# A change to a kernel

A Trainium2 kernel in raw Bass. Each change is traced through the code before it is run; then its result is given, and at the end why.

## The inputs

From the reference program:

~~~python
kernel_name = 'mk_dlrm_tower_d1_rec_r8_38ba11'
~~~

The reference program's inputs, by name, type and shape:

~~~text
r_dense_proj: float32 [2048, 128]
ids: int32 [2048, 26]
tbl_0: float32 [1250, 128]
tbl_1: float32 [125000, 128]
tbl_2: float32 [12500, 128]
tbl_3: float32 [12500, 128]
tbl_4: float32 [1000, 128]
tbl_5: float32 [12500, 128]
tbl_6: float32 [1250, 128]
tbl_7: float32 [1250, 128]
tbl_8: float32 [1000, 128]
tbl_9: float32 [1250, 128]
tbl_10: float32 [1000, 128]
tbl_11: float32 [12500, 128]
tbl_12: float32 [1000, 128]
tbl_13: float32 [1000, 128]
tbl_14: float32 [1250, 128]
tbl_15: float32 [12500, 128]
tbl_16: float32 [1250, 128]
tbl_17: float32 [12500, 128]
tbl_18: float32 [1250, 128]
tbl_19: float32 [1250, 128]
tbl_20: float32 [12500, 128]
tbl_21: float32 [1000, 128]
tbl_22: float32 [12500, 128]
tbl_23: float32 [1250, 128]
tbl_24: float32 [1250, 128]
tbl_25: float32 [1000, 128]
W_top1: float32 [607, 512]
b_top1: float32 [512]
W_top2: float32 [512, 256]
b_top2: float32 [256]
W_top3: float32 [256, 1]
~~~

## The kernel

This version passes the check below.

~~~python
import concourse.bass as bass
from concourse import mybir
from contextlib import ExitStack
import numpy as np
N_TABLES = 26
N_MATRIX = 8
def lookup_order(sizes):
    smallest = sorted(range(len(sizes)), key=lambda f: (sizes[f], f))[:N_MATRIX]
    return [f for f in range(len(sizes)) if f not in smallest] + smallest
def pair_rows(first_row, order):
    vector = [0] + [1 + f for f in order]
    n_vec = len(vector)
    rows, cols = np.triu_indices(n_vec, k=1)
    place = np.zeros((n_vec, n_vec), dtype=np.int64)
    place[rows, cols] = np.arange(len(rows))
    place[cols, rows] = np.arange(len(rows))
    return np.array([first_row + place[vector[n], vector[(n + k) % n_vec]]
                     for n in range(n_vec) for k in range(1, n_vec // 2 + 1)])
def dlrm_tower(nc, dense, ids_gather, ids_matrix, gather_tables, matrix_tables,
               w1_dense, w1_pairs, w1_again, b1, w2, b2, w3, y):
    fp32 = mybir.dt.float32
    fp32r = mybir.dt.float32r
    ALU = mybir.AluOpType
    ACT = mybir.ActivationFunctionType
    P = 128
    B, D = dense.shape
    NGT = len(gather_tables)
    NMT = len(matrix_tables)
    NT_ = 1 + NGT
    NV = NT_ + NMT
    PITCH = 32
    KD = NV // 2
    NC = 3
    KP = NV * KD // NC
    Q = 32
    NQ = P // Q
    U = 2
    UB = U * P
    TURNS = B // UB
    G4 = 4
    NG = -(-NT_ // G4)
    MG = -(-NMT // 2)
    KV = 125
    CV = [t.shape[0] // KV for t in matrix_tables]
    RING = 3
    EARLY = RING
    H1 = w1_dense.shape[1]
    H2 = w2.shape[1]
    C1, C2 = H1 // P, H2 // P
    assert all(t.shape[0] % KV == 0 for t in matrix_tables)
    groups = [list(range(g * G4, min(NT_, (g + 1) * G4))) for g in range(NG)]
    gathers = [len([v for v in g if v > 0]) for g in groups]
    ctx = ExitStack()
    with ctx:
        def sb(name, shape, dt=fp32):
            return ctx.enter_context(nc.sbuf_tensor(name, shape, dt))
        def pb(name, shape):
            return ctx.enter_context(nc.psum_tensor(name, shape, fp32))
        def sem(name):
            return ctx.enter_context(nc.semaphore(name))
        index = [sb(f"index{u}", [P, NGT], mybir.dt.int32) for u in range(U)]
        rows = [sb(f"rows{u}", [P, NT_ * D]) for u in range(U)]
        vecs = [sb(f"vecs{u}", [D, P, NV]) for u in range(U)]
        ids_early = sb("ids_early", [KV, EARLY, UB], mybir.dt.int32)
        ids_late = sb("ids_late", [KV, NMT - EARLY, UB], mybir.dt.int32)
        row_no = sb("row_no", [KV, 1], mybir.dt.int32)
        row_nof = sb("row_nof", [KV, 1])
        select = [sb(f"select{i}", [KV, max(CV[i::RING]), UB], fp32r) for i in range(RING)]
        staged = sb("staged", [P, 2 * max(CV) * D])
        RAW = max(CV) * D
        raw_at = [staged[0:KV, 0:RAW], staged[0:KV, RAW:2 * RAW],
                  rows[1][0:KV, D:D + CV[2] * D], rows[1][0:KV, D + CV[2] * D:D + (CV[2] + CV[3]) * D]]
        RAW_OF = [0, 1, 2, 3] + [m % 2 for m in range(4, NMT)]
        def table_raw(m):
            return raw_at[RAW_OF[m]][:, 0:CV[m] * D].rearrange("p (c d) -> p c d", d=D)
        table_hi = [sb(f"table_hi{m}", [KV, CV[m], D], fp32r) for m in range(NMT)]
        table_lo = [sb(f"table_lo{m}", [KV, CV[m], D], fp32r) for m in range(NMT)]
        GRAM = (NV + KD) * PITCH
        gram_b = sb("gram_b", [P, U * GRAM])
        assert C1 * UB + C2 * UB + U * NV * KD <= 2 * max(CV) * D
        h1_t = staged[:, 0:C1 * UB].rearrange("p (c b) -> p c b", b=UB)
        h2_t = staged[:, C1 * UB:(C1 + C2) * UB].rearrange("p (c b) -> p c b", b=UB)
        pairs_b = [staged[:, (C1 + C2) * UB + u * NV * KD:(C1 + C2) * UB + (u + 1) * NV * KD]
                   for u in range(U)]
        pairs_hi = sb("pairs_hi", [KP, NC, UB], fp32r)
        pairs_lo = sb("pairs_lo", [KP, NC, UB], fp32r)
        dense_hi = sb("dense_hi", [D, UB], fp32r)
        dense_lo = sb("dense_lo", [D, UB], fp32r)
        h1_hi = sb("h1_hi", [P, C1, UB], fp32r)
        h1_lo = sb("h1_lo", [P, C1, UB], fp32r)
        y_row = sb("y_row", [1, UB])
        ident = sb("ident", [P, P])
        w1d = sb("w1d", [D, H1])
        w1e = sb("w1e", [D, H1])
        assert NC * H1 + C1 * H2 <= U * GRAM
        w1p = gram_b[0:KP, 0:NC * H1].rearrange("p (c n) -> p c n", n=H1)
        w2s = gram_b[:, NC * H1:NC * H1 + C1 * H2].rearrange("p (c n) -> p c n", n=H2)
        w1s_hi = sb("w1s_hi", [D, H1], fp32r)
        w1s_lo = sb("w1s_lo", [D, H1], fp32r)
        w1p_hi = sb("w1p_hi", [KP, NC, H1], fp32r)
        w1p_lo = sb("w1p_lo", [KP, NC, H1], fp32r)
        w2_hi = sb("w2_hi", [P, C1, H2], fp32r)
        w2_lo = sb("w2_lo", [P, C1, H2], fp32r)
        w3s = sb("w3s", [P, C2])
        b1s = sb("b1s", [P, C1])
        b2s = sb("b2s", [P, C2])
        vec_ps = [pb(f"vec_ps{i}", [P, 512]) for i in range(3)]
        gram_ps = pb("gram_ps", [P, Q * PITCH])
        pair_ps = vec_ps[2]
        h1_ps = pb("h1_ps", [P, C1, UB])
        h2_ps = pb("h2_ps", [P, C2, UB])
        index_in = [sem(f"index_in{u}") for u in range(U)]
        dense_in = [sem(f"dense_in{u}") for u in range(U)]
        early_in = sem("early_in")
        late_in = sem("late_in")
        table_in = [sem(f"table_in{i}") for i in range(4)]
        gathered = [[sem(f"gathered{u}_{g}") for g in range(NG)] for u in range(U)]
        tiles_begun = sem("tiles_begun")
        weights_in = sem("weights_in")
        ident_zero = sem("ident_zero")
        ident_ready = sem("ident_ready")
        row_no_made = sem("row_no_made")
        row_no_ready = sem("row_no_ready")
        hi_ready = sem("hi_ready")
        lo_ready = sem("lo_ready")
        w1_summed = sem("w1_summed")
        weights_hi = sem("weights_hi")
        weights_lo = sem("weights_lo")
        ids_ahead = sem("ids_ahead")
        gram_cleared = sem("gram_cleared")
        selected = sem("selected")
        looked_up = sem("looked_up")
        looked_kept = sem("looked_kept")
        vec_made = sem("vec_made")
        kept_act = sem("kept_act")
        kept_dve = sem("kept_dve")
        gram_made = sem("gram_made")
        gram_kept = sem("gram_kept")
        pairs_picked = sem("pairs_picked")
        pairs_made = sem("pairs_made")
        pairs_high = sem("pairs_high")
        pairs_low = sem("pairs_low")
        dense_high = sem("dense_high")
        dense_low = sem("dense_low")
        h1_made = sem("h1_made")
        h1_kept = sem("h1_kept")
        h1_high = sem("h1_high")
        h1_low = sem("h1_low")
        h2_made = sem("h2_made")
        h2_kept = sem("h2_kept")
        y_made = sem("y_made")
        y_kept = sem("y_kept")
        y_out = sem("y_out")
        T_PER_TURN = U * NG
        LOOKED = [("M", g) for g in range(MG)]
        LOOKED_FIRST = LOOKED
        LOOKED_LATER = LOOKED[:2] + [("X", U - 1 - U)] + LOOKED[2:]
        T_FIRST = [("T", k) for k in range(NG)]
        T_SECOND = [("T", k) for k in range(NG, T_PER_TURN)]
        USUAL = LOOKED_LATER + T_FIRST + T_SECOND + [("X", 0)]
        IN_FIRST_TURN = LOOKED_FIRST + T_FIRST + T_SECOND + [("X", 0)]
        IN_LAST_TURN = LOOKED_LATER + T_FIRST + [("X", 0)] + T_SECOND + [("X", U - 1)]
        def bank_of(user):
            kind, n = user
            return {"M": n % 2, "T": n % 3, "X": 2}[kind]
        def by_act(k):
            return k % 2 == 0
        def groups_kept(engine_is_act, k):
            return len([i for i in range(k + 1) if by_act(i) == engine_is_act])
        PER_ACT = groups_kept(True, T_PER_TURN - 1)
        PER_DVE = groups_kept(False, T_PER_TURN - 1)
        def wait_emptied(pe, turn, user, turns_ago):
            kind, n = user
            if kind == "M":
                pe.wait_ge(looked_kept, turn * MG + (n + 1 - turns_ago * MG))
            elif kind == "X":
                pe.wait_ge(pairs_high, turn * U + (n + 1 - turns_ago * U))
                pe.wait_ge(pairs_low, turn * U + (n + 1 - turns_ago * U))
            elif by_act(n):
                pe.wait_ge(kept_act, turn * PER_ACT + (groups_kept(True, n) - turns_ago * PER_ACT))
            else:
                pe.wait_ge(kept_dve, turn * PER_DVE + (groups_kept(False, n) - turns_ago * PER_DVE))
        def wait_bank(pe, turn, user, first, last=False):
            users = IN_FIRST_TURN if first else IN_LAST_TURN if last else USUAL
            before = [x for x in users[:users.index(user)] if bank_of(x) == bank_of(user)]
            if before:
                wait_emptied(pe, turn, before[-1], 0)
            elif not first:
                wait_emptied(pe, turn, [x for x in USUAL if bank_of(x) == bank_of(user)][-1], 1)
        block = ctx.enter_context(nc.Block())
        ids_g = ids_gather.rearrange("(t p) f -> t p f", p=P)
        dense_rows = dense.rearrange("(t p) d -> t p d", p=P)
        y_rows = y.rearrange("(t b) o -> t o b", b=UB)
        ROUNDS = TURNS - 1 + U
        ALL = slice(0, UB)
        TILE = [slice(u * P, (u + 1) * P) for u in range(U)]
        ids_m = ids_matrix.rearrange("f (t b) -> t f b", b=UB)
        def on_all(turn, lo, hi):
            return ids_m[turn, lo:hi, :].rearrange("f (o b) -> o f b", o=1).broadcast_to([KV, hi - lo, UB])
        @block.sync
        def _(sp):
            for u in range(U):
                sp.dma_start(index[u][:, :], ids_g[u, :, :]).then_inc(index_in[u], 16)
            sp.dma_start(ids_early[:, :, :], on_all(0, 0, EARLY)).then_inc(early_in, 16)
            for m in range(NMT):
                if m >= 4:
                    sp.wait_ge(lo_ready, max(n for n in range(m) if RAW_OF[n] == RAW_OF[m]) + 1)
                sp.dma_start(table_raw(m),
                             matrix_tables[m].rearrange("(c k) d -> k c d", k=KV)).then_inc(table_in[RAW_OF[m]], 16)
                if m == 3:
                    sp.dma_start(ids_late[:, :, :], on_all(0, EARLY, NMT)).then_inc(late_in, 16)
                    for u in range(U):
                        sp.dma_start(rows[u][:, 0:D], dense_rows[u, :, :]).then_inc(dense_in[u], 16)
            with sp.Fori(1, TURNS) as i:
                sp.wait_ge(selected, (i - 1) * NMT + EARLY)
                sp.dma_start(ids_early[:, :, :], on_all(i, 0, EARLY)).then_inc(early_in, 16)
                sp.wait_ge(selected, i * NMT)
                sp.dma_start(ids_late[:, :, :], on_all(i, EARLY, NMT)).then_inc(late_in, 16)
                for u in range(U):
                    sp.wait_ge(vec_made, (i * U + (u - U + 1)) * NG)
                    sp.dma_start(index[u][:, :], ids_g[i * U + u, :, :]).then_inc(index_in[u], 16)
                    sp.dma_start(rows[u][:, 0:D], dense_rows[i * U + u, :, :]).then_inc(dense_in[u], 16)
        @block.gpsimd
        def _(pool):
            nc.gpsimd.iota(row_no[:, :], pattern=[[0, 1]], base=0, channel_multiplier=1).then_inc(row_no_made, 1)
            nc.gpsimd.memset(ident[:, :], 0.0).then_inc(ident_zero, 1)
            pool.wait_ge(ident_zero, 1)
            nc.gpsimd.affine_select(out=ident[:, :], in_=ident[:, :], compare_op=ALU.not_equal, fill=1.0, base=0,
                                    pattern=[[-1, P]], channel_multiplier=1).then_inc(ident_ready, 1)
            def gather_tile(turn, u, first):
                if not first:
                    pool.wait_ge(vec_made, (turn * U + (u - U + 1)) * NG)
                pool.wait_ge(index_in[u], (turn + 1) * 16)
                pool.sem_inc(tiles_begun, 1)
                for g in range(NG):
                    for v in groups[g]:
                        if v > 0:
                            nc.gpsimd.indirect_dma_start(
                                out=rows[u][:, v * D:(v + 1) * D], out_offset=None, in_=gather_tables[v - 1][:, :],
                                in_offset=bass.IndirectOffsetOnAxis(ap=index[u][:, v - 1:v], axis=0),
                            ).then_inc(gathered[u][g], 16)
            gather_tile(0, 0, True)
            pool.wait_ge(lo_ready, 4)
            gather_tile(0, 1, True)
            with pool.Fori(1, TURNS) as i:
                for u in range(U):
                    gather_tile(i, u, False)
        @block.tensor
        def _(pe):
            def look_up(turn, group, first):
                wait_bank(pe, turn, ("M", group), first)
                for m in range(2 * group, min(2 * group + 2, NMT)):
                    if first:
                        pe.wait_ge(hi_ready, m + 1)
                        pe.wait_ge(lo_ready, m + 1)
                    pe.wait_ge(selected, turn * NMT + (m + 1))
                    out = vec_ps[bank_of(("M", group))][:, (m % 2) * UB:(m % 2 + 1) * UB]
                    for c in range(CV[m]):
                        nc.tensor.matmul(out, table_hi[m][:, c, :], select[m % RING][:, c, :], start=c == 0, stop=False)
                        last = nc.tensor.matmul(out, table_lo[m][:, c, :], select[m % RING][:, c, :], start=False,
                                                stop=c == CV[m] - 1)
                    last.then_inc(looked_up, 1)
            def tile_vectors(turn, u, first, last_turn=False):
                for g in range(NG):
                    if g == 0:
                        pe.wait_ge(dense_in[u], (turn + 1) * 16)
                    pe.wait_ge(gathered[u][g], (turn + 1) * (16 * gathers[g]))
                    mine = ("T", u * NG + g)
                    wait_bank(pe, turn, mine, first, last_turn)
                    for k, v in enumerate(groups[g]):
                        last = nc.tensor.transpose(vec_ps[bank_of(mine)][:, k * P:(k + 1) * P],
                                                   rows[u][:, v * D:(v + 1) * D], ident[:, :])
                    last.then_inc(vec_made, 1)
            def tile_gram(turn, u, first):
                pe.wait_ge(kept_act, turn * PER_ACT + groups_kept(True, u * NG + NG - 1))
                pe.wait_ge(kept_dve, turn * PER_DVE + groups_kept(False, u * NG + NG - 1))
                pe.wait_ge(looked_kept, (turn + 1) * MG)
                if not (first and u == 0):
                    pe.wait_ge(gram_kept, turn * U + u)
                for j in range(Q):
                    for q in range(NQ):
                        mine = vecs[u][:, q * Q + j, :]
                        last = nc.tensor.matmul(gram_ps[q * Q:q * Q + NV, j * PITCH:j * PITCH + NV], mine, mine,
                                                start=True, stop=True)
                last.then_inc(gram_made, 1)
            def tile_pairs(turn, tile, first, last_turn=False):
                u = tile % U
                pe.wait_ge(pairs_picked, turn * U + (tile + 1))
                wait_bank(pe, turn, ("X", tile), first, last_turn)
                for c in range(NC):
                    last = nc.tensor.transpose(pair_ps[0:KP, c * P:(c + 1) * P], pairs_b[u][:, c * KP:(c + 1) * KP],
                                               ident[:, :])
                last.then_inc(pairs_made, 1)
            def products(out, w_hi, w_lo, x_hi, x_lo, start, stop):
                nc.tensor.matmul(out, w_hi, x_lo, start=start, stop=False)
                nc.tensor.matmul(out, w_lo, x_hi, start=False, stop=False)
                return nc.tensor.matmul(out, w_hi, x_hi, start=False, stop=stop)
            def layer1(rnd, cols, tiles, first):
                for part in (pairs_high, pairs_low, dense_high, dense_low):
                    pe.wait_ge(part, tiles)
                if not first:
                    pe.wait_ge(h1_kept, rnd * C1)
                for o in range(C1):
                    out, rows_o = h1_ps[:, o, cols], slice(o * P, (o + 1) * P)
                    products(out, w1s_hi[:, rows_o], w1s_lo[:, rows_o], dense_hi[:, cols], dense_lo[:, cols], True, False)
                    for c in range(NC):
                        last = products(out, w1p_hi[:, c, rows_o], w1p_lo[:, c, rows_o], pairs_hi[:, c, cols],
                                        pairs_lo[:, c, cols], False, c == NC - 1)
                    last.then_inc(h1_made, 1)
            def layer2(rnd, cols, first):
                if not first:
                    pe.wait_ge(y_kept, rnd)
                pe.wait_ge(h1_high, (rnd + 1) * (C1 // 2))
                pe.wait_ge(h1_low, (rnd + 1) * (C1 // 2))
                for o in range(C2):
                    rows_o = slice(o * P, (o + 1) * P)
                    for c in range(C1):
                        last = products(h2_ps[:, o, cols], w2_hi[:, c, rows_o], w2_lo[:, c, rows_o], h1_hi[:, c, cols],
                                        h1_lo[:, c, cols], c == 0, c == C1 - 1)
                    last.then_inc(h2_made, 1)
            def layer3(rnd, cols):
                pe.wait_ge(h2_kept, (rnd + 1) * C2)
                for c in range(C2):
                    last = nc.tensor.matmul(h2_ps[0:1, 0, cols], w3s[:, c:c + 1], h2_t[:, c, cols], start=c == 0,
                                            stop=c == C2 - 1)
                last.then_inc(y_made, 1)
            def turn_all(turn, before, first, second, last=False):
                for group in range(MG):
                    look_up(turn, group, first)
                    if group == 1 and not first:
                        tile_pairs(turn, -1, False)
                tile_vectors(turn, 0, first)
                if not first:
                    layer1(before, ALL, before * U + U, second)
                tile_gram(turn, 0, first)
                if not first:
                    layer2(before, ALL, second)
                if last:
                    tile_pairs(turn, 0, first, True)
                    layer3(before, ALL)
                    layer1(turn, TILE[0], turn * U + 1, False)
                    layer2(turn, TILE[0], False)
                    layer3(turn, TILE[0])
                    tile_vectors(turn, 1, first, True)
                else:
                    tile_vectors(turn, 1, first)
                    tile_pairs(turn, 0, first)
                    if not first:
                        layer3(before, ALL)
                tile_gram(turn, 1, first)
            pe.wait_ge(ident_ready, 1)
            pe.wait_ge(gram_cleared, 1)
            turn_all(0, None, True, False)
            pe.wait_ge(weights_hi, 3)
            pe.wait_ge(weights_lo, 3)
            turn_all(1, 0, False, True)
            with pe.Fori(2, TURNS - 1) as i:
                turn_all(i, i - 1, False, False)
            turn_all(TURNS - 1, TURNS - 2, False, False, last=True)
            tile_pairs(TURNS - 1, U - 1, False, True)
            layer1(ROUNDS - 1, TILE[1], TURNS * U, False)
            layer2(ROUNDS - 1, TILE[1], False)
            layer3(ROUNDS - 1, TILE[1])
        @block.scalar
        def _(act):
            def load_weights():
                act.dma_start(w1d[:, :], w1_dense[:, :]).then_inc(weights_in, 16)
                act.dma_start(w1e[:, :], w1_again[:, :]).then_inc(weights_in, 16)
                act.dma_start(w1p, w1_pairs.rearrange("(c k) n -> k c n", k=KP)).then_inc(weights_in, 16)
                act.dma_start(w2s, w2.rearrange("(c k) n -> k c n", k=P)).then_inc(weights_in, 16)
                with nc.allow_non_contiguous_dma(reason="small columns, once"):
                    act.dma_start(w3s[:, :], w3.rearrange("(c k) o -> k (c o)", k=P)).then_inc(weights_in, 16)
                    act.dma_start(b1s[:, :], b1.rearrange("(c k) -> k c", k=P)).then_inc(weights_in, 16)
                    act.dma_start(b2s[:, :], b2.rearrange("(c k) -> k c", k=P)).then_inc(weights_in, 16)
            def raise_table(m):
                act.wait_ge(table_in[RAW_OF[m]], RAW_OF[:m + 1].count(RAW_OF[m]) * 16)
                nc.scalar.copy(table_hi[m][:, :, :], table_raw(m)).then_inc(hi_ready, 1)
            def keep_looked_up(turn, group, first):
                n = min(2, NMT - 2 * group)
                act.wait_ge(looked_up, turn * NMT + (2 * group + n))
                if group == 0 and not first:
                    act.wait_ge(gram_made, turn * U)
                at = NT_ + 2 * group
                for u in range(U):
                    src = vec_ps[bank_of(("M", group))][:, 0:n * UB].rearrange("p (m u b) -> p u b m", u=U, b=P)
                    last = nc.scalar.copy(vecs[u][:, :, at:at + n], src[:, u])
                last.then_inc(looked_kept, 1)
            def keep_pairs(turn, u):
                act.wait_ge(pairs_made, turn * U + (u + 1))
                nc.scalar.copy(pairs_hi[:, :, TILE[u]],
                               pair_ps[0:KP, 0:NC * P].rearrange("p (c b) -> p c b", b=P)).then_inc(pairs_high, 1)
            def keep_vectors(turn, u):
                for g in range(NG):
                    k = u * NG + g
                    bank = vec_ps[bank_of(("T", k))]
                    if not by_act(k):
                        continue
                    act.wait_ge(vec_made, turn * (U * NG) + (u * NG + g + 1))
                    n = len(groups[g])
                    nc.scalar.copy(vecs[u][:, :, g * G4:g * G4 + n],
                                   bank[:, 0:n * P].rearrange("p (v b) -> p b v", b=P)).then_inc(kept_act, 1)
            def keep_dense(turn, u):
                act.wait_ge(kept_act, turn * PER_ACT + groups_kept(True, u * NG + NG - 1))
                act.wait_ge(kept_dve, turn * PER_DVE + groups_kept(False, u * NG + NG - 1))
                nc.scalar.copy(dense_hi[:, TILE[u]], vecs[u][:, :, 0]).then_inc(dense_high, 1)
            def relu1(rnd, cols, first):
                if not first:
                    act.wait_ge(h2_made, rnd * C2)
                for o in range(C1):
                    act.wait_ge(h1_made, rnd * C1 + (o // 2 * 2 + 2))
                    nc.scalar.activation(h1_t[:, o, cols], h1_ps[:, o, cols], ACT.Relu,
                                         bias=b1s[:, o:o + 1]).then_inc(h1_kept, 1)
                    if o % 2:
                        act.wait_ge(h1_kept, rnd * C1 + (o + 1))
                        nc.scalar.copy(h1_hi[:, o - 1:o + 1, cols], h1_t[:, o - 1:o + 1, cols]).then_inc(h1_high, 1)
            def relu2(rnd, cols, first):
                if not first:
                    act.wait_ge(y_made, rnd)
                act.wait_ge(h2_made, (rnd + 1) * C2)
                for o in range(C2):
                    nc.scalar.activation(h2_t[:, o, cols], h2_ps[:, o, cols], ACT.Relu,
                                         bias=b2s[:, o:o + 1]).then_inc(h2_kept, 1)
            def give_y(turn, rnd, cols, first):
                act.wait_ge(y_made, rnd + 1)
                if not first:
                    act.wait_ge(y_out, rnd * 16)
                nc.scalar.copy(y_row[:, cols], h2_ps[0:1, 0, cols]).then_inc(y_kept, 1)
                act.wait_ge(y_kept, rnd + 1)
                act.dma_start(y_rows[turn, :, cols], y_row[:, cols]).then_inc(y_out, 16)
            def turn_all(turn, before, first, second, last=False):
                for group in range(MG):
                    keep_looked_up(turn, group, first)
                    if first and group == 0:
                        for m in range(6, NMT):
                            raise_table(m)
                    if first and group == 1:
                        act.wait_ge(weights_in, 7 * 16)
                        nc.scalar.copy(w1p_hi[:, :, :], w1p).then_inc(weights_hi, 1)
                        nc.scalar.copy(w2_hi[:, :, :], w2s).then_inc(weights_hi, 1)
                    if group == 1 and not first:
                        keep_pairs(before, U - 1)
                if first:
                    act.wait_ge(w1_summed, 1)
                    nc.scalar.copy(w1s_hi[:, :], w1d[:, :]).then_inc(weights_hi, 1)
                keep_vectors(turn, 0)
                if not first:
                    relu1(before, ALL, second)
                keep_dense(turn, 0)
                if not first:
                    relu2(before, ALL, second)
                if last:
                    keep_pairs(turn, 0)
                    give_y(before, before, ALL, second)
                    relu1(turn, TILE[0], False)
                    relu2(turn, TILE[0], False)
                    give_y(turn, turn, TILE[0], False)
                    keep_vectors(turn, 1)
                    keep_dense(turn, 1)
                else:
                    keep_vectors(turn, 1)
                    keep_dense(turn, 1)
                    keep_pairs(turn, 0)
                    if not first:
                        give_y(before, before, ALL, second)
            for m in range(6):
                raise_table(m)
                if m == 3:
                    load_weights()
            turn_all(0, None, True, False)
            turn_all(1, 0, False, True)
            with act.Fori(2, TURNS - 1) as i:
                turn_all(i, i - 1, False, False)
            turn_all(TURNS - 1, TURNS - 2, False, False, last=True)
            keep_pairs(TURNS - 1, U - 1)
            relu1(ROUNDS - 1, TILE[1], False)
            relu2(ROUNDS - 1, TILE[1], False)
            give_y(TURNS - 1, ROUNDS - 1, TILE[1], False)
            act.wait_ge(y_out, ROUNDS * 16)
        @block.vector
        def _(dve):
            nc.vector.memset(gram_ps[:, :], 0.0).then_inc(gram_cleared, 1)
            dve.wait_ge(row_no_made, 1)
            nc.vector.tensor_copy(row_nof[:, :], row_no[:, :]).then_inc(row_no_ready, 1)
            def split_table(m):
                dve.wait_ge(hi_ready, m + 1)
                nc.vector.tensor_tensor(table_lo[m][:, :, :], table_raw(m),
                                        table_hi[m][:, :, :].bitcast(fp32), ALU.subtract).then_inc(lo_ready, 1)
            def make_ahead(turn, late):
                half = ids_late if late else ids_early
                dve.wait_ge(late_in if late else early_in, (turn + 1) * 16)
                nc.vector.tensor_scalar(half[:, :, :], half[:, :, :], row_nof[:, 0:1],
                                        None, ALU.subtract).then_inc(ids_ahead, 1)
            def make_selection(turn, m, first):
                if m in (0, EARLY):
                    late = int(m == EARLY)
                    make_ahead(turn, late)
                    dve.wait_ge(ids_ahead, turn * 2 + (late + 1))
                if m >= RING:
                    dve.wait_ge(looked_up, turn * NMT + (m - RING + 1))
                elif not first:
                    last_user = max(n for n in range(NMT) if n % RING == m % RING)
                    dve.wait_ge(looked_up, turn * NMT + (last_user + 1 - NMT))
                ids = ids_early[:, m, :] if m < EARLY else ids_late[:, m - EARLY, :]
                for c in range(CV[m]):
                    last = nc.vector.tensor_scalar(select[m % RING][:, c, :], ids, float(c * KV), None, ALU.is_equal)
                last.then_inc(selected, 1)
            def lower_pairs(turn, u):
                dve.wait_ge(pairs_high, turn * U + (u + 1))
                nc.vector.tensor_tensor(pairs_lo[:, :, TILE[u]], pair_ps[0:KP, 0:NC * P].rearrange("p (c b) -> p c b", b=P),
                                        pairs_hi[:, :, TILE[u]].bitcast(fp32), ALU.subtract).then_inc(pairs_low, 1)
            def lower_dense(turn, u):
                dve.wait_ge(dense_high, turn * U + (u + 1))
                nc.vector.tensor_tensor(dense_lo[:, TILE[u]], vecs[u][:, :, 0], dense_hi[:, TILE[u]].bitcast(fp32),
                                        ALU.subtract).then_inc(dense_low, 1)
            def lower_h1(rnd, cols):
                for bank in range(C1 // 2):
                    two = slice(2 * bank, 2 * bank + 2)
                    dve.wait_ge(h1_high, rnd * (C1 // 2) + (bank + 1))
                    nc.vector.tensor_tensor(h1_lo[:, two, cols], h1_t[:, two, cols], h1_hi[:, two, cols].bitcast(fp32),
                                            ALU.subtract).then_inc(h1_low, 1)
            def sum_weights():
                dve.wait_ge(weights_in, 7 * 16)
                nc.vector.tensor_tensor(w1d[:, :], w1d[:, :], w1e[:, :], ALU.add).then_inc(w1_summed, 1)
            def split_weights():
                for n, (lo, hi, w) in enumerate(((w1p_lo[:, :, :], w1p_hi[:, :, :], w1p), (w2_lo[:, :, :], w2_hi[:, :, :], w2s),
                                                 (w1s_lo[:, :], w1s_hi[:, :], w1d[:, :]))):
                    dve.wait_ge(weights_hi, n + 1)
                    nc.vector.tensor_tensor(lo, w, hi.bitcast(fp32), ALU.subtract).then_inc(weights_lo, 1)
            def keep_vectors(turn, u, first):
                for g in range(NG):
                    if by_act(u * NG + g):
                        continue
                    dve.wait_ge(vec_made, turn * (U * NG) + (u * NG + g + 1))
                    n = len(groups[g])
                    nc.vector.tensor_copy(vecs[u][:, :, g * G4:g * G4 + n],
                                          vec_ps[bank_of(("T", u * NG + g))][:, 0:n * P].rearrange("p (v b) -> p b v", b=P)
                                          ).then_inc(kept_dve, 1)
            def turn_products(turn, u, first):
                dve.wait_ge(gram_made, turn * U + (u + 1))
                if not first:
                    dve.wait_ge(pairs_made, turn * U + (u - U + 1))
                src = gram_ps[:, :].rearrange("p (j m) -> p m j", m=PITCH)
                nc.vector.transpose(gram_b[:, u * GRAM:u * GRAM + NV * PITCH], src[:, 0:NV, :])
                nc.vector.transpose(gram_b[:, u * GRAM + NV * PITCH:(u + 1) * GRAM], src[:, 0:KD, :]).then_inc(gram_kept, 1)
                dve.wait_ge(gram_kept, turn * U + (u + 1))
                picked = bass.AP(gram_b, u * GRAM + PITCH, [[U * GRAM, P], [PITCH + 1, NV], [PITCH, KD]])
                nc.vector.tensor_copy(pairs_b[u].rearrange("p (n k) -> p n k", k=KD),
                                      picked).then_inc(pairs_picked, 1)
            def turn_all(turn, before, first, second, last):
                for m in range(EARLY, NMT):
                    if first and m >= 4:
                        split_table(m)
                    if first and m == NMT - 1:
                        sum_weights()
                    make_selection(turn, m, first)
                if not first:
                    lower_pairs(before, U - 1)
                keep_vectors(turn, 0, first)
                if first:
                    split_weights()
                if not last:
                    for m in range(2):
                        make_selection(turn + 1, m, False)
                if not first:
                    lower_h1(before, ALL)
                lower_dense(turn, 0)
                if not last:
                    make_selection(turn + 1, EARLY - 1, False)
                turn_products(turn, 0, first)
                if last:
                    lower_pairs(turn, 0)
                    lower_h1(turn, TILE[0])
                    keep_vectors(turn, 1, first)
                    lower_dense(turn, 1)
                else:
                    keep_vectors(turn, 1, first)
                    lower_dense(turn, 1)
                    lower_pairs(turn, 0)
                turn_products(turn, 1, first)
            dve.wait_ge(row_no_ready, 1)
            make_selection(0, 0, True)
            split_table(0)
            split_table(1)
            make_selection(0, 1, True)
            split_table(2)
            make_selection(0, 2, True)
            split_table(3)
            turn_all(0, None, True, False, False)
            with dve.Fori(1, TURNS - 1) as i:
                turn_all(i, i - 1, False, False, False)
            turn_all(TURNS - 1, TURNS - 2, False, False, True)
            lower_pairs(TURNS - 1, U - 1)
            lower_h1(ROUNDS - 1, TILE[1])
def kernel(r_dense_proj, ids, W_top1, b_top1, W_top2, b_top2, W_top3, **tables):
    import concourse.bacc as bacc
    from concourse.bass_utils import run_bass_kernel_spmd
    nc = bacc.Bacc("TRN2", target_bir_lowering=False, num_devices=1, dynamic_dma_scratch_size=8192)
    arrays = {}
    def given(name, a):
        a = np.ascontiguousarray(a)
        arrays[name] = a
        return nc.dram_tensor(name, a.shape, mybir.dt.from_np(a.dtype), kind="ExternalInput").ap()
    D = r_dense_proj.shape[1]
    W = np.asarray(W_top1)
    ids = np.asarray(ids)
    order = lookup_order([tables[f"tbl_{f}"].shape[0] for f in range(N_TABLES)])
    gather, matrix = order[:-N_MATRIX], order[-N_MATRIX:]
    args = [
        given("dense", r_dense_proj), given("ids_gather", ids[:, gather]), given("ids_matrix", ids[:, matrix].T),
        [given(f"tbl_{f}", tables[f"tbl_{f}"]) for f in gather],
        [given(f"tbl_{f}", tables[f"tbl_{f}"]) for f in matrix],
        given("w1_dense", W[0:D]), given("w1_pairs", W[pair_rows(D, order)]), given("w1_again", W[W.shape[0] - D:]),
        given("b1", b_top1), given("w2", W_top2), given("b2", b_top2), given("w3", W_top3),
    ]
    y = nc.dram_tensor("y", (r_dense_proj.shape[0], W_top3.shape[1]), mybir.dt.float32, kind="ExternalOutput").ap()
    dlrm_tower(nc, *args, y)
    r = run_bass_kernel_spmd(nc, [arrays], core_ids=[0])
    return r.results[0]["y"]
~~~

## The check

Each version is built for the chip and then run in the instruction-level simulator with its race detector on. The run must end, and the outputs must be finite and agree with the reference within bounds. A version can fail by a data race, a semaphore race, a deadlock, NaN or inf, wrong values, a read of memory that it has not written, or a refusal by the build. The simulator fills memory that was never written with NaN and refuses most reads of bytes that still belong to an earlier tile.

## Change 1, to the kernel above

~~~diff
--- before.py
+++ after.py
@@ -159,7 +159,7 @@
         T_SECOND = [("T", k) for k in range(NG, T_PER_TURN)]
         USUAL = LOOKED_LATER + T_FIRST + T_SECOND + [("X", 0)]
         IN_FIRST_TURN = LOOKED_FIRST + T_FIRST + T_SECOND + [("X", 0)]
-        IN_LAST_TURN = LOOKED_LATER + T_FIRST + [("X", 0)] + T_SECOND + [("X", U - 1)]
+        IN_LAST_TURN = USUAL + [("X", U - 1)]
         def bank_of(user):
             kind, n = user
             return {"M": n % 2, "T": n % 3, "X": 2}[kind]
@@ -191,8 +191,6 @@
         ids_g = ids_gather.rearrange("(t p) f -> t p f", p=P)
         dense_rows = dense.rearrange("(t p) d -> t p d", p=P)
         y_rows = y.rearrange("(t b) o -> t o b", b=UB)
-        ROUNDS = TURNS - 1 + U
-        ALL = slice(0, UB)
         TILE = [slice(u * P, (u + 1) * P) for u in range(U)]
         ids_m = ids_matrix.rearrange("f (t b) -> t f b", b=UB)
         def on_all(turn, lo, hi):
@@ -260,13 +258,13 @@
                         last = nc.tensor.matmul(out, table_lo[m][:, c, :], select[m % RING][:, c, :], start=False,
                                                 stop=c == CV[m] - 1)
                     last.then_inc(looked_up, 1)
-            def tile_vectors(turn, u, first, last_turn=False):
+            def tile_vectors(turn, u, first):
                 for g in range(NG):
                     if g == 0:
                         pe.wait_ge(dense_in[u], (turn + 1) * 16)
                     pe.wait_ge(gathered[u][g], (turn + 1) * (16 * gathers[g]))
                     mine = ("T", u * NG + g)
-                    wait_bank(pe, turn, mine, first, last_turn)
+                    wait_bank(pe, turn, mine, first)
                     for k, v in enumerate(groups[g]):
                         last = nc.tensor.transpose(vec_ps[bank_of(mine)][:, k * P:(k + 1) * P],
                                                    rows[u][:, v * D:(v + 1) * D], ident[:, :])
@@ -295,58 +293,50 @@
                 nc.tensor.matmul(out, w_hi, x_lo, start=start, stop=False)
                 nc.tensor.matmul(out, w_lo, x_hi, start=False, stop=False)
                 return nc.tensor.matmul(out, w_hi, x_hi, start=False, stop=stop)
-            def layer1(rnd, cols, tiles, first):
+            def layer1(turn, first):
                 for part in (pairs_high, pairs_low, dense_high, dense_low):
-                    pe.wait_ge(part, tiles)
-                if not first:
-                    pe.wait_ge(h1_kept, rnd * C1)
+                    pe.wait_ge(part, (turn + 1) * U)
+                if not first:
+                    pe.wait_ge(h1_kept, turn * C1)
                 for o in range(C1):
-                    out, rows_o = h1_ps[:, o, cols], slice(o * P, (o + 1) * P)
-                    products(out, w1s_hi[:, rows_o], w1s_lo[:, rows_o], dense_hi[:, cols], dense_lo[:, cols], True, False)
+                    out, rows_o = h1_ps[:, o, :], slice(o * P, (o + 1) * P)
+                    products(out, w1s_hi[:, rows_o], w1s_lo[:, rows_o], dense_hi[:, :], dense_lo[:, :], True, False)
                     for c in range(NC):
-                        last = products(out, w1p_hi[:, c, rows_o], w1p_lo[:, c, rows_o], pairs_hi[:, c, cols],
-                                        pairs_lo[:, c, cols], False, c == NC - 1)
+                        last = products(out, w1p_hi[:, c, rows_o], w1p_lo[:, c, rows_o], pairs_hi[:, c, :],
+                                        pairs_lo[:, c, :], False, c == NC - 1)
                     last.then_inc(h1_made, 1)
-            def layer2(rnd, cols, first):
-                if not first:
-                    pe.wait_ge(y_kept, rnd)
-                pe.wait_ge(h1_high, (rnd + 1) * (C1 // 2))
-                pe.wait_ge(h1_low, (rnd + 1) * (C1 // 2))
+            def layer2(turn, first):
+                if not first:
+                    pe.wait_ge(y_kept, turn)
+                pe.wait_ge(h1_high, (turn + 1) * (C1 // 2))
+                pe.wait_ge(h1_low, (turn + 1) * (C1 // 2))
                 for o in range(C2):
                     rows_o = slice(o * P, (o + 1) * P)
                     for c in range(C1):
-                        last = products(h2_ps[:, o, cols], w2_hi[:, c, rows_o], w2_lo[:, c, rows_o], h1_hi[:, c, cols],
-                                        h1_lo[:, c, cols], c == 0, c == C1 - 1)
+                        last = products(h2_ps[:, o, :], w2_hi[:, c, rows_o], w2_lo[:, c, rows_o], h1_hi[:, c, :],
+                                        h1_lo[:, c, :], c == 0, c == C1 - 1)
                     last.then_inc(h2_made, 1)
-            def layer3(rnd, cols):
-                pe.wait_ge(h2_kept, (rnd + 1) * C2)
+            def layer3(turn):
+                pe.wait_ge(h2_kept, (turn + 1) * C2)
                 for c in range(C2):
-                    last = nc.tensor.matmul(h2_ps[0:1, 0, cols], w3s[:, c:c + 1], h2_t[:, c, cols], start=c == 0,
+                    last = nc.tensor.matmul(h2_ps[0:1, 0, :], w3s[:, c:c + 1], h2_t[:, c, :], start=c == 0,
                                             stop=c == C2 - 1)
                 last.then_inc(y_made, 1)
-            def turn_all(turn, before, first, second, last=False):
+            def turn_all(turn, before, first, second):
                 for group in range(MG):
                     look_up(turn, group, first)
                     if group == 1 and not first:
                         tile_pairs(turn, -1, False)
                 tile_vectors(turn, 0, first)
                 if not first:
-                    layer1(before, ALL, before * U + U, second)
+                    layer1(before, second)
                 tile_gram(turn, 0, first)
                 if not first:
-                    layer2(before, ALL, second)
-                if last:
-                    tile_pairs(turn, 0, first, True)
-                    layer3(before, ALL)
-                    layer1(turn, TILE[0], turn * U + 1, False)
-                    layer2(turn, TILE[0], False)
-                    layer3(turn, TILE[0])
-                    tile_vectors(turn, 1, first, True)
-                else:
-                    tile_vectors(turn, 1, first)
-                    tile_pairs(turn, 0, first)
-                    if not first:
-                        layer3(before, ALL)
+                    layer2(before, second)
+                tile_vectors(turn, 1, first)
+                tile_pairs(turn, 0, first)
+                if not first:
+                    layer3(before)
                 tile_gram(turn, 1, first)
             pe.wait_ge(ident_ready, 1)
             pe.wait_ge(gram_cleared, 1)
@@ -354,13 +344,12 @@
             pe.wait_ge(weights_hi, 3)
             pe.wait_ge(weights_lo, 3)
             turn_all(1, 0, False, True)
-            with pe.Fori(2, TURNS - 1) as i:
+            with pe.Fori(2, TURNS) as i:
                 turn_all(i, i - 1, False, False)
-            turn_all(TURNS - 1, TURNS - 2, False, False, last=True)
             tile_pairs(TURNS - 1, U - 1, False, True)
-            layer1(ROUNDS - 1, TILE[1], TURNS * U, False)
-            layer2(ROUNDS - 1, TILE[1], False)
-            layer3(ROUNDS - 1, TILE[1])
+            layer1(TURNS - 1, False)
+            layer2(TURNS - 1, False)
+            layer3(TURNS - 1)
         @block.scalar
         def _(act):
             def load_weights():
@@ -403,31 +392,31 @@
                 act.wait_ge(kept_act, turn * PER_ACT + groups_kept(True, u * NG + NG - 1))
                 act.wait_ge(kept_dve, turn * PER_DVE + groups_kept(False, u * NG + NG - 1))
                 nc.scalar.copy(dense_hi[:, TILE[u]], vecs[u][:, :, 0]).then_inc(dense_high, 1)
-            def relu1(rnd, cols, first):
-                if not first:
-                    act.wait_ge(h2_made, rnd * C2)
+            def relu1(turn, first):
+                if not first:
+                    act.wait_ge(h2_made, turn * C2)
                 for o in range(C1):
-                    act.wait_ge(h1_made, rnd * C1 + (o // 2 * 2 + 2))
-                    nc.scalar.activation(h1_t[:, o, cols], h1_ps[:, o, cols], ACT.Relu,
+                    act.wait_ge(h1_made, turn * C1 + (o // 2 * 2 + 2))
+                    nc.scalar.activation(h1_t[:, o, :], h1_ps[:, o, :], ACT.Relu,
                                          bias=b1s[:, o:o + 1]).then_inc(h1_kept, 1)
                     if o % 2:
-                        act.wait_ge(h1_kept, rnd * C1 + (o + 1))
-                        nc.scalar.copy(h1_hi[:, o - 1:o + 1, cols], h1_t[:, o - 1:o + 1, cols]).then_inc(h1_high, 1)
-            def relu2(rnd, cols, first):
-                if not first:
-                    act.wait_ge(y_made, rnd)
-                act.wait_ge(h2_made, (rnd + 1) * C2)
+                        act.wait_ge(h1_kept, turn * C1 + (o + 1))
+                        nc.scalar.copy(h1_hi[:, o - 1:o + 1, :], h1_t[:, o - 1:o + 1, :]).then_inc(h1_high, 1)
+            def relu2(turn, first):
+                if not first:
+                    act.wait_ge(y_made, turn)
+                act.wait_ge(h2_made, (turn + 1) * C2)
                 for o in range(C2):
-                    nc.scalar.activation(h2_t[:, o, cols], h2_ps[:, o, cols], ACT.Relu,
+                    nc.scalar.activation(h2_t[:, o, :], h2_ps[:, o, :], ACT.Relu,
                                          bias=b2s[:, o:o + 1]).then_inc(h2_kept, 1)
-            def give_y(turn, rnd, cols, first):
-                act.wait_ge(y_made, rnd + 1)
-                if not first:
-                    act.wait_ge(y_out, rnd * 16)
-                nc.scalar.copy(y_row[:, cols], h2_ps[0:1, 0, cols]).then_inc(y_kept, 1)
-                act.wait_ge(y_kept, rnd + 1)
-                act.dma_start(y_rows[turn, :, cols], y_row[:, cols]).then_inc(y_out, 16)
-            def turn_all(turn, before, first, second, last=False):
+            def give_y(turn, first):
+                act.wait_ge(y_made, turn + 1)
+                if not first:
+                    act.wait_ge(y_out, turn * 16)
+                nc.scalar.copy(y_row[:, :], h2_ps[0:1, 0, :]).then_inc(y_kept, 1)
+                act.wait_ge(y_kept, turn + 1)
+                act.dma_start(y_rows[turn, :, :], y_row[:, :]).then_inc(y_out, 16)
+            def turn_all(turn, before, first, second):
                 for group in range(MG):
                     keep_looked_up(turn, group, first)
                     if first and group == 0:
@@ -444,38 +433,28 @@
                     nc.scalar.copy(w1s_hi[:, :], w1d[:, :]).then_inc(weights_hi, 1)
                 keep_vectors(turn, 0)
                 if not first:
-                    relu1(before, ALL, second)
+                    relu1(before, second)
                 keep_dense(turn, 0)
                 if not first:
-                    relu2(before, ALL, second)
-                if last:
-                    keep_pairs(turn, 0)
-                    give_y(before, before, ALL, second)
-                    relu1(turn, TILE[0], False)
-                    relu2(turn, TILE[0], False)
-                    give_y(turn, turn, TILE[0], False)
-                    keep_vectors(turn, 1)
-                    keep_dense(turn, 1)
-                else:
-                    keep_vectors(turn, 1)
-                    keep_dense(turn, 1)
-                    keep_pairs(turn, 0)
-                    if not first:
-                        give_y(before, before, ALL, second)
+                    relu2(before, second)
+                keep_vectors(turn, 1)
+                keep_dense(turn, 1)
+                keep_pairs(turn, 0)
+                if not first:
+                    give_y(before, second)
             for m in range(6):
                 raise_table(m)
                 if m == 3:
                     load_weights()
             turn_all(0, None, True, False)
             turn_all(1, 0, False, True)
-            with act.Fori(2, TURNS - 1) as i:
+            with act.Fori(2, TURNS) as i:
                 turn_all(i, i - 1, False, False)
-            turn_all(TURNS - 1, TURNS - 2, False, False, last=True)
             keep_pairs(TURNS - 1, U - 1)
-            relu1(ROUNDS - 1, TILE[1], False)
-            relu2(ROUNDS - 1, TILE[1], False)
-            give_y(TURNS - 1, ROUNDS - 1, TILE[1], False)
-            act.wait_ge(y_out, ROUNDS * 16)
+            relu1(TURNS - 1, False)
+            relu2(TURNS - 1, False)
+            give_y(TURNS - 1, False)
+            act.wait_ge(y_out, TURNS * 16)
         @block.vector
         def _(dve):
             nc.vector.memset(gram_ps[:, :], 0.0).then_inc(gram_cleared, 1)
@@ -512,11 +491,11 @@
                 dve.wait_ge(dense_high, turn * U + (u + 1))
                 nc.vector.tensor_tensor(dense_lo[:, TILE[u]], vecs[u][:, :, 0], dense_hi[:, TILE[u]].bitcast(fp32),
                                         ALU.subtract).then_inc(dense_low, 1)
-            def lower_h1(rnd, cols):
+            def lower_h1(turn):
                 for bank in range(C1 // 2):
                     two = slice(2 * bank, 2 * bank + 2)
-                    dve.wait_ge(h1_high, rnd * (C1 // 2) + (bank + 1))
-                    nc.vector.tensor_tensor(h1_lo[:, two, cols], h1_t[:, two, cols], h1_hi[:, two, cols].bitcast(fp32),
+                    dve.wait_ge(h1_high, turn * (C1 // 2) + (bank + 1))
+                    nc.vector.tensor_tensor(h1_lo[:, two, :], h1_t[:, two, :], h1_hi[:, two, :].bitcast(fp32),
                                             ALU.subtract).then_inc(h1_low, 1)
             def sum_weights():
                 dve.wait_ge(weights_in, 7 * 16)
@@ -546,7 +525,7 @@
                 picked = bass.AP(gram_b, u * GRAM + PITCH, [[U * GRAM, P], [PITCH + 1, NV], [PITCH, KD]])
                 nc.vector.tensor_copy(pairs_b[u].rearrange("p (n k) -> p n k", k=KD),
                                       picked).then_inc(pairs_picked, 1)
-            def turn_all(turn, before, first, second, last):
+            def turn_all(turn, before, first, last):
                 for m in range(EARLY, NMT):
                     if first and m >= 4:
                         split_table(m)
@@ -558,21 +537,22 @@
                 keep_vectors(turn, 0, first)
                 if first:
                     split_weights()
-                if not last:
-                    for m in range(2):
+                    turn_products(turn, 0, first)
+                    lower_dense(turn, 0)
+                    keep_vectors(turn, 1, first)
+                    for m in range(EARLY):
                         make_selection(turn + 1, m, False)
-                if not first:
-                    lower_h1(before, ALL)
-                lower_dense(turn, 0)
-                if not last:
-                    make_selection(turn + 1, EARLY - 1, False)
-                turn_products(turn, 0, first)
-                if last:
+                    lower_dense(turn, 1)
                     lower_pairs(turn, 0)
-                    lower_h1(turn, TILE[0])
-                    keep_vectors(turn, 1, first)
-                    lower_dense(turn, 1)
                 else:
+                    if not last:
+                        for m in range(2):
+                            make_selection(turn + 1, m, False)
+                    lower_h1(before)
+                    lower_dense(turn, 0)
+                    if not last:
+                        make_selection(turn + 1, EARLY - 1, False)
+                    turn_products(turn, 0, first)
                     keep_vectors(turn, 1, first)
                     lower_dense(turn, 1)
                     lower_pairs(turn, 0)
@@ -585,12 +565,12 @@
             split_table(2)
             make_selection(0, 2, True)
             split_table(3)
-            turn_all(0, None, True, False, False)
+            turn_all(0, None, True, False)
             with dve.Fori(1, TURNS - 1) as i:
-                turn_all(i, i - 1, False, False, False)
-            turn_all(TURNS - 1, TURNS - 2, False, False, True)
+                turn_all(i, i - 1, False, False)
+            turn_all(TURNS - 1, TURNS - 2, False, True)
             lower_pairs(TURNS - 1, U - 1)
-            lower_h1(ROUNDS - 1, TILE[1])
+            lower_h1(TURNS - 1)
 def kernel(r_dense_proj, ids, W_top1, b_top1, W_top2, b_top2, W_top3, **tables):
     import concourse.bacc as bacc
     from concourse.bass_utils import run_bass_kernel_spmd
~~~

### Trace

1. The diff, in order.
 - `IN_LAST_TURN` becomes `USUAL + [("X", U - 1)]`. This affects bank waits only.
 - `ROUNDS` and `ALL` are deleted.
 - Tensor: `tile_vectors` loses `last_turn`. `layer1/2/3` take a turn and use all 256 columns of h1_ps, h2_ps, dense_*, pairs_*, h1_*. `turn_all` loses its last-turn branch, the loop runs `Fori(2, TURNS)`, and the epilogue runs full-width layers.
 - Scalar: `relu1`, `relu2`, `give_y` go full width, the loop runs to TURNS, and the final wait is `y_out >= TURNS*16`.
 - Vector: `lower_h1(turn)` goes full width. `turn_all` loses `second`; turn 0 gets a new order, other turns keep the usual one, and the last turn loses its special one.

2. Names and arguments. Every printed use of `ROUNDS` and `ALL` is replaced, and `TILE` stays for keep_pairs, keep_dense, lower_pairs and lower_dense. Vector calls are `turn_all(0, None, True, False)`, `turn_all(i, i - 1, False, False)` and `(TURNS - 1, TURNS - 2, False, True)` against `(turn, before, first, last)`. Tensor and scalar pass four arguments to `(turn, before, first, second)`. `wait_bank` keeps `last`, which `tile_pairs` still passes. No dangling name is found.

3. Sizes. There are 18 gathered tables, so NT_=19, NG=5, T_PER_TURN=10, MG=4, NMT=8, U=2. Even k goes to scalar and odd k to vector, so PER_ACT = PER_DVE = 5.

4. Turn 0 on vector is now: selections 3..7, `keep_vectors(0,0)`, `split_weights`, `turn_products(0,0)`, `lower_dense(0,0)`, `keep_vectors(0,1)`, selections of turn 1 for m=0..2, `lower_dense(0,1)`, `lower_pairs(0,0)`, `turn_products(0,1)`. Can the earlier `dve.wait_ge(gram_made, 1)` hang? Tensor issues look-ups, `tile_vectors(0,0)`, then `tile_gram(0,0)`, which needs kept_act 3, kept_dve 2 and looked_kept 4. Vector's two copies (k=1,3) precede the wait, and all eight turn-0 selections precede it too. `not (first and u == 0)` skips gram_kept. It is reached.

5. `lower_dense(0,0)` waits dense_high 1; scalar's `keep_dense(0,0)` needs only kept counts 3 and 2. `keep_vectors(0,1)` needs vec_made 6, 8, 10. Tensor's bank waits there: T5 after T2 (scalar), T6 after T3 (vector, done), T7 after T4, T8 after T5 (vector, k=5, just copied), T9 after T6 (scalar). The gathers for tile 1 need lo_ready 4, met long before. No cycle there.

6. The selections of turn 1 come after `keep_vectors(0,1)`. `make_ahead(1, 0)` waits early_in 32. The sync loop at i=1 first waits `selected >= 3`, true since before turn 0, and its preceding table loads need lo_ready only up to 6, all split by then. ids_ahead must be 3; turn 0 gave 2 and this gives the third. Slots wait looked_up 7, 8 and 6 for m=0,1,2, and tensor has done all eight look-ups. Nothing that tensor needs to finish turn 0 lies behind these.

7. `lower_dense(0,1)` waits dense_high 2, given after kept counts 5 and 5. `lower_pairs(0,0)` waits pairs_high 1: tensor's `tile_pairs(0,0)` waits pairs_picked 1, given by the early `turn_products(0,0)`, and bank 2's earlier user T8 (scalar). `tile_gram(0,1)` waits gram_kept 1, already given. The last vector step gets gram_made 2, so turn 0 ends.

8. Aliases hit earlier by `turn_products(0,0)`. It writes gram_b, where `w1p` and `w2s` lie. Scalar's reads of both end before `dve.wait_ge(weights_hi, n + 1)` reaches 3; vector's own two reads are earlier instructions, with the w1s subtract and the gram_made wait in between. The Trainium skill's vector page says the queue is strict FIFO and the next operation does not start until the pipe empties, and its warning is about read-after-write, not this write-after-read. For pairs_b inside `staged`, the last raw table read is `split_table(7)`, earlier on vector, behind `hi_ready >= 8`. Both regions are free.

9. Has `lower_dense(0,0)`, now after the gram copy, lost its protection against scalar overwriting `vecs[0][:, :, 0]` in turn 1? Scalar's `keep_vectors(1,0)` waits vec_made 11. Tensor gets there after `tile_gram(0,1)`, which waits kept_dve 5; the increments for k=5,7,9 follow `lower_dense(0,0)` on vector. For tile 1, column 0 is overwritten by k=5, a vector copy, later in the same queue. Closed by `pe.wait_ge(kept_dve, ...)`.

10. `lower_dense(0,1)` follows the turn-1 selections, which can let look_up(1,0) start. The scalar copies from it write columns 19 and up of vecs, not column 0, and pairs_lo, dense_lo are read only by `layer1(0)`, which waits 2 of each. Different bytes, so nothing conflicts.

11. Middle turn, i=2. Vector runs lower_pairs, keep_vectors, two selections, lower_h1(1), lower_dense, third selection, products, as before. `layer1(1, False)` waits 4 of each part and h1_kept C1; this equals the old `before * U + U` and `rnd * C1`. `layer2` waits y_kept 1, `give_y(1)` waits y_made 2 and y_out 16. Counts match.

12. Last turn, t = TURNS-1. Tensor: layer1(t-1), gram 0, layer2(t-1), vectors 1, pairs 0, layer3(t-1), gram 1. Scalar and vector use the same order, without the selections of `turn + 1`. Bank waits use `USUAL`, true now: T5 follows T2, and X0 follows T8.

13. Epilogue. `tile_pairs(t, 1, False, True)` finds `("X", 0)` as the previous bank-2 user and waits pairs_high and pairs_low 2t+1, supplied in turn t. Scalar `keep_pairs(t,1)` and vector `lower_pairs(t,1)` bring both to 2t+2, as dense already is. `layer1(t)` waits h1_kept t*C1; relu1 has run t times. `relu1` waits h2_made t*C2, and layer2(t-1) before that waited h1_low, so h1_t and h1_lo are free. `layer2(t)` waits y_kept t, given by give_y(t-1). `relu2` waits y_made t. The final y_out is TURNS*16, one DMA per turn. Consistent.

14. Is a half-tile overwritten while a full-width layer1(t-1) reads it? `keep_dense(t,0)` follows relu1(t-1), whose last h1_made wait is t*C1. `keep_pairs(t,0)` waits a pairs_made that tensor issues after layer1(t-1), and the Trainium skill's tensor page says matmuls complete in program order. Both closed.

15. Full-width PSUM. Each h1_ps or h2_ps group of 256 fp32 columns is half a bank and completes before the next start flag in that bank, so a cleared bit costs no partial sum. Scalar waits both halves through `o // 2 * 2 + 2`. y_row and `y_rows[turn, :, :]` are both [1, 256].

16. Weighing: no fault was found. The riskiest access is the early gram_b write over the weights, closed by `dve.wait_ge(weights_hi, n + 1)` and vector queue order. The second is the moved `lower_dense(0,0)`, closed by the kept_dve wait in tile_gram. The forecast is that the version passes.

Verdict before the run: it passes the check (chance of passing: 90 in 100).

### Result

The version failed with a data race.

~~~text
RaceCondition: Single-core race (core 0)
WRITE(gram_b) without proper synchronization with prior op READ(gram_b) which is DVE instruction #82, but this WRITE is only synchronized with DVE instructions through #81.
Prior Instruction I-2513 : DVE TensorTensor wait:S[weights_hi]>=1 out=[dt.float32r@w1p_lo_set:[[1536, 117], [1, 1536]]] in=[dt.float32@gram_b_set:[[2560, 117], [1, 1536]], dt.float32@w1p_hi_set:[[1536, 117], [1, 1536]]] op=AluOpType.subtract  update:S[weights_lo]++1
Current Instruction I-2519 : DVE StreamTranspose wait:S[gram_made]>=1 out=[dt.float32@gram_b_set:[[2560, 128], [1, 864]]] in=[dt.float32@gram_ps_set:[[1024, 128], [1, 27], [32, 32]]] 
~~~

## Trying a fix

DVE #82, I-2513, is the first subtract of `split_weights`: it reads `w1p`, the first 1536 columns of `gram_b`. I-2519 is the first transpose of `turn_products(0, 0)`, which writes columns 0 to 863. Its wait, `gram_made` 1, leads through `tile_gram` to `kept_dve` 2, so it covers DVE only through the k=3 copy, #81. The `weights_hi` waits order scalar's reads, not vector's own. Before the change, `make_selection(1, 0, False)` stood between: its `ids_ahead` 3 wait counted an increment issued after the splits. The new first-turn order calls `turn_products(turn, 0, first)` directly after `split_weights()`. A repair must wait for those reads to complete. `weights_lo` 3 counts all three subtracts; placed between the two calls, it keeps the new order and runs only in turn 0.

~~~diff
--- before.py
+++ after.py
@@ -538,4 +538,5 @@
                 if first:
                     split_weights()
+                    dve.wait_ge(weights_lo, 3)
                     turn_products(turn, 0, first)
                     lower_dense(turn, 0)
~~~

The wait orders both transposes, and later the second tile's writes over `w2s`, after every weight subtract. It cannot hang: the three increments stand before it on vector, and their `weights_hi` waits were already needed. No count changes, and tensor's own `weights_lo` 3 wait stays valid. The moved `lower_dense` reads remain covered by `kept_dve` 5 and the later chain through tensor. A second fault hidden behind the first is the remaining risk, and looks small. Chance of passing: 91 in 100.

The patched version passed the check.

The pass confirms that the first products now wait for the weight reads; the patched version was not run on a chip. The patch cures the fault and keeps the new first-turn order. Count 3 asks slightly more than `gram_b` needs, since the third subtract reads `w1d`. No other place calls for mending: later turns run no `split_weights`.

## Why change 1 failed

The deciding rule comes from the message: on vector, a write after a read of the same bytes needs an explicit drain or a semaphore chain that includes the read. Before change 1 the self-wait in `make_selection` supplied it.

Harm on a chip is unclear and likely absent (not run): the Trainium skill's tensor page calls this queue strict FIFO and two subtracts intervene, while the hazard measured on its vector page is read-after-write.

The trace in hindsight. Step 8 found the right pair and closed it wrongly: "vector's own two reads are earlier instructions, with the w1s subtract and the gram_made wait in between." It took queue position for ordering, and step 16 repeats that. Following that wait back through `tile_gram` would have shown that it stops before `split_weights`; listing the waits removed from between the two calls would have shown the one on `ids_ahead` leaving. Its remark that the warning concerns read-after-write does not license skipping a write-after-read wait. Its citation is also loose: strict FIFO stands on the tensor page, and the vector page adds that a next operation which is not held starts earlier.

Step 8 checks `w2s` too, which the first products do not reach: they write (27 + 13) * 32 = 1280 columns, while `w2s` starts at 3 * 512 = 1536; only `w1p` is hit. Its claim for `staged` holds, since `split_table(7)` precedes the k=3 copy.

Step 9 closes tile 1 by "later in the same queue", the same false reason; the conclusion stands through the `gram_kept` wait in `turn_products(0, 1)`, which follows `lower_dense(0,1)`.

To carry over. When instructions on one vector queue are moved together over the same bytes, list the waits that used to lie between them, and follow each remaining wait back to the last vector instruction it covers. Vector queue order alone does not satisfy this race detector, even for a write after a read.
